# A change to a kernel

A Trainium2 kernel in raw Bass. Each change is traced through the code before it is run; then its result is given, and at the end why.

## The inputs

From the reference program:

~~~python
kernel_name = 'mk_adj_preln_d2_adj_r2_643c5d'
_drawn_inputs = setup_inputs
def setup_inputs(seed: int=0):
    np.random.seed(seed)
    _w = jnp.asarray
    def _rec_inputs():
        import jax
        import jax.numpy as jnp
        _gk = jax.random.key(seed)
        x = -0.000929 + 1 * jax.random.normal(jax.random.fold_in(_gk, 1), (4096, 128), jnp.float32)
        _w = (1.0 + jnp.arange(4096, dtype=jnp.float32)) ** (-0.5)
        _w = _w / _w.mean()
        _pij = jnp.clip(0.00195312 * _w[:, None] * _w[None, :], 0.0, 1.0)
        _a = jax.random.uniform(jax.random.fold_in(_gk, 2), (4096, 4096)) < _pij
        _a = jnp.logical_or(_a, jnp.eye(4096, dtype=bool))
        _af = _a.astype(jnp.float32)
        _af = _af * jax.random.uniform(jax.random.fold_in(_gk, 3), (4096, 4096), jnp.float32, 0.05, 1)
        adj = _af
        return (x, adj)
    x, adj = _rec_inputs()
    def _L0_gnn_setup():
        import jax, jax.numpy as jnp
        import numpy as np
        N, E, D = (4096, 4096, 128)
        key = jax.random.key(seed)
        k1, k2 = jax.random.split(key)
        X = jax.random.normal(k1, (N, D), dtype=jnp.float32)
        H = jax.random.uniform(k2, (N, E), dtype=jnp.float32)
        return {'X': X, 'H': H}
    _L0_gnn_all = _L0_gnn_setup()
    _L0_gnn_in = {k: v for k, v in _L0_gnn_all.items() if k in ()}
    del _L0_gnn_all
    def _L1_gnn_setup():
        import jax, jax.numpy as jnp
        import numpy as np
        N = 8192
        U = 128
        AVG_DEGREE = 32
        key = jax.random.key(seed)
        kx, ka, kw = jax.random.split(key, 3)
        x = jax.random.normal(kx, (N, U), dtype=jnp.float32)
        adj = (jax.random.uniform(ka, (N, N)) < AVG_DEGREE / N).astype(jnp.float32)
        W = jax.random.normal(kw, (U, U), dtype=jnp.float32) * 0.05
        b = jnp.zeros((U,), dtype=jnp.float32)
        return {'x': x, 'adj': adj, 'W': W, 'b': b}
    _L1_gnn_all = _L1_gnn_setup()
    _L1_gnn_in = {k: v for k, v in _L1_gnn_all.items() if k in ('W', 'b')}
    del _L1_gnn_all
    return {'x': x, 'adj': adj, 'L1_gnn_W': _L1_gnn_in['W'], 'L1_gnn_b': _L1_gnn_in['b']}
def setup_inputs(seed=0):
    import zlib
    import numpy as np
    out = dict(_drawn_inputs(seed))
    spreads = {'L1_gnn_b': (0.0, 0.1)}
    factors = {}
    for name, (base, spread) in spreads.items():
        noise = np.random.default_rng([zlib.crc32(name.encode()), seed]).standard_normal(out[name].shape)
        drawn = base * np.exp(spread * noise) if base else spread * noise
        out[name] = jnp.asarray(drawn.astype(out[name].dtype))
    for name, factor in factors.items():
        out[name] = (out[name] * factor).astype(out[name].dtype)
    return out
~~~

## The kernel

This version passes the check below.

~~~python
import concourse.bass as bass
from concourse import mybir
from contextlib import ExitStack
P = 128
N = 4096
NT = N // P
EPS = 1e-5
FLT_MAX = 3.4028234663852886e38
QUARTERS = 4
QC = N // QUARTERS
PAIRS = NT // 2
RAW1 = 4
RING1 = 3
HEAD = ((0, 4), (4, 16), (16, 32))
WHOLE1 = (0, 2, 4, 7, 9, 11, 14)
WHOLE1_FIRST = (0, 1, 2, 3, 4, 5, 7, 9, 11, 14)
SPLIT_ROWS = (6, 8, 10, 12, 13, 15, 1, 3, 5)
SB = 32
BC = QC // (P // SB)
GROUP = 512
GB = GROUP // SB
GROUPS = N // GROUP
UC = 2
QU = 4
QT = QU * UC
WHOLE3 = (0, 3, 6, 8, 11, 14)
SPLIT3 = tuple(j for j in range(QUARTERS * QU) if j not in WHOLE3)
RAW3 = 4
TURN = 5
RING3 = 3
ORDER = (0, 1, 2, 3, 4, 5, 6, 7, 7, 6, 0, 1, 2, 3, 4, 5)
FIRST = ((0, 0), (0, 1), (0, 2), (1, 0), (1, 1), (1, 2), (0, 3), (1, 3))
PIECES = FIRST + tuple((n, q) for n in range(2, 2 * GROUPS) for q in range(QUARTERS))
SWEEP2 = GROUPS * QUARTERS
UNITS3 = QU * len(PIECES)
KEPT = range(SWEEP2, SWEEP2 + RAW3)
SP_BLOCKS, ACT_BLOCKS = (0, 1), (2, 3)
def build(nc, x_in, adj, w_in, b_in, out):
    f32, f32r = mybir.dt.float32, mybir.dt.float32r
    ALU, ACT = mybir.AluOpType, mybir.ActivationFunctionType
    x_tiles = x_in.rearrange("(t p) d -> p t d", p=P)
    adj_tiles = adj.rearrange("(t p) c -> p t c", p=P)
    adj_blocks = adj.rearrange("(t p) c -> p t c", p=SB)
    nodes = "(q b m c) d -> q b c m d"
    x_nodes = x_in.rearrange(nodes, q=QUARTERS, b=P // SB, m=QT, c=SB)
    out_nodes = out.rearrange(nodes, q=QUARTERS, b=P // SB, m=QT, c=SB)
    ctx = ExitStack()
    with ctx:
        def sb(name, shape, dt=f32, into=ctx):
            return into.enter_context(nc.sbuf_tensor(name, shape, dt))
        def ps(name, shape):
            return ctx.enter_context(nc.psum_tensor(name, shape, f32))
        def sem(name):
            return ctx.enter_context(nc.semaphore(name))
        x = sb("x", [P, NT, P])
        ident = sb("ident", [P, P])
        w = sb("w", [P, P])
        bias = sb("bias", [P, P])
        ones = sb("ones", [P, 2])
        consts = sb("consts", [P, 3])
        f2_hi = sb("f2_hi", [P, UC * len(SPLIT3), P], f32r)
        f2_lo = sb("f2_lo", [P, UC * len(SPLIT3), P], f32r)
        f2_w = sb("f2_w", [P, UC * len(WHOLE3), P])
        stats = sb("stats", [P, 16, 6])
        mv = sb("mv", [P, NT, 2])
        norm = sb("norm", [P, 4, NT])
        deg = sb("deg", [P, 5, QT])
        sweep1, sweep2 = ExitStack(), ExitStack()
        raw1 = sb("raw1", [P, RAW1, 2, QC], into=sweep1)
        a_hi = sb("a_hi", [P, RING1, 2, QC], f32r, into=sweep1)
        a_lo = sb("a_lo", [P, RING1, 2, QC], f32r, into=sweep1)
        h = sb("h", [P, NT, P], into=sweep1)
        h_hi = sb("h_hi", [P, 2 * len(SPLIT_ROWS), P], f32r, into=sweep1)
        h_lo = sb("h_lo", [P, 2 * len(SPLIT_ROWS), P], f32r, into=sweep1)
        msgT = sb("msgT", [P, QC], into=sweep1)
        degs = sb("degs", [P, QC], into=sweep1)
        u = sb("u", [P, QT, P], into=sweep1)
        sweep1.close()
        raw3 = {n: sb(f"raw3_{n}", [P, GB, BC], into=sweep2) for n in (1, 2, 3)}
        f3_hi = sb("f3_hi", [P, UC * len(SPLIT3), P], f32r, into=sweep2)
        f3_lo = sb("f3_lo", [P, UC * len(SPLIT3), P], f32r, into=sweep2)
        f3_w = sb("f3_w", [P, UC * len(WHOLE3), P], into=sweep2)
        nT = sb("nT", [P, 2, QC], into=sweep2)
        zs = sb("zs", [P, 2, QT, P], into=sweep2)
        at_hi = sb("at_hi", [P, RING3, UC, GROUP], f32r, into=sweep2)
        at_lo = sb("at_lo", [P, RING3, UC, GROUP], f32r, into=sweep2)
        gap = sb("gap", [P, 3 * 1024], into=sweep2)
        raw3[0] = sb("raw3_0", [P, GB, BC], into=sweep2)
        turned = sb("turned", [P, TURN, UC, GROUP], into=sweep2)
        sweep2.close()
        m_ps = ps("m_ps", [P, QC])
        dg = ps("dg", [P, 2, QC])
        tp = ps("tp", [P, 2, 512])
        x_loaded = [sem(f"x_loaded{b}") for b in range(len(HEAD))]
        nodes_loaded = sem("nodes_loaded")
        w_loaded, b_loaded = sem("w_loaded"), sem("b_loaded")
        consts_set, consts_ready = sem("consts_set"), sem("consts_ready")
        raw1_loaded = [sem(f"raw1_loaded{n}") for n in range(RAW1)]
        mv_ready = sem("mv_ready")
        norm_ready = sem("norm_ready")
        h_ready = sem("h_ready")
        h_lo_ready = sem("h_lo_ready")
        hi1_done, lo1_done = sem("hi1_done"), sem("lo1_done")
        deg_added = sem("deg_added")
        degs_ready = sem("degs_ready")
        p1_done = sem("p1_done")
        half_done = sem("half_done")
        msgT_copied = sem("msgT_copied")
        msg_turned = sem("msg_turned")
        inv_ready = sem("inv_ready")
        u_ready = sem("u_ready")
        relu_done = sem("relu_done")
        h2_ready = sem("h2_ready")
        dve_step, act_step, pool_step = sem("dve_step"), sem("act_step"), sem("pool_step")
        raw3_loaded = [sem(f"raw3_loaded{n}") for n in range(RAW3)]
        t3_done = sem("t3_done")
        hi3_done, lo3_done = sem("hi3_done"), sem("lo3_done")
        m3_done = sem("m3_done")
        n_copied = sem("n_copied")
        xw_done = sem("xw_done")
        z_ready = sem("z_ready")
        x1_split, x1_ready = sem("x1_split"), sem("x1_ready")
        silu_done = sem("silu_done")
        y_ready = sem("y_ready")
        y_out = [sem("y_out0"), sem("y_out1")]
        block = ctx.enter_context(nc.Block())
        def whole1(v):
            return v % PAIRS in (WHOLE1_FIRST if v < PAIRS else WHOLE1)
        splits1 = [v for v in range(QUARTERS * PAIRS) if not whole1(v)]
        def split1(v):
            return splits1.index(v)
        def whole3(unit):
            return PIECES[unit // QU][1] * QU + unit % QU in WHOLE3
        splits3 = [unit for unit in range(UNITS3) if not whole3(unit)]
        def split3(unit):
            return splits3.index(unit)
        def last_unit(n):
            return max(QU * i + QU - 1 for i in range(len(PIECES)) if PIECES[i][0] == n)
        def first_unit(n):
            return min(QU * i for i in range(len(PIECES)) if PIECES[i][0] == n)
        def piece_loads(i):
            return i // RAW3 + (1 if i < SWEEP2 else 0)
        def pair_of(n):
            return n // 2
        def group_after(unit, later):
            ends = [n for n in range(2 * GROUPS) if last_unit(n) == unit - later]
            return ends[0] if ends else None
        def compact(tiles, kind):
            return UC * kind.index(tiles // UC) + tiles % UC
        def split_tiles(q):
            return sum(UC for j in SPLIT3 if j < q * QU)
        def turned_free(eng, unit):
            back = unit - TURN
            if back >= 0:
                if whole3(back):
                    eng.wait_ge(m3_done, back + 1)
                else:
                    eng.wait_ge(lo3_done, split3(back) + 1)
        def raw3_free(eng, i):
            if i in (1, 2, 3):
                eng.wait_ge(p1_done, 62 if i == 1 else 64)
                eng.wait_ge(deg_added, 62 if i == 1 else 64)
            elif i >= RAW3:
                eng.wait_ge(t3_done, QU * (i - RAW3 + 1))
        def load3(eng, i, blocks):
            n, q = PIECES[i]
            rows = slice(ORDER[n] * GB, (ORDER[n] + 1) * GB)
            raw3_free(eng, i)
            for b in blocks:
                eng.dma_start(raw3[i % RAW3][b * SB:(b + 1) * SB],
                              adj_blocks[:, rows, q * QC + b * BC:q * QC + (b + 1) * BC])\
                   .then_inc(raw3_loaded[i % RAW3], 16)
        def turned_nodes(dst, half=None):
            blocks = slice(0, P // SB) if half is None else slice(2 * half, 2 * half + 2)
            return dst.rearrange("p (m b c) -> p b m c", b=P // SB, c=SB)[:, blocks]
        def natural(src):
            return src.rearrange("p (b m c) -> p b m c", m=QT, c=SB)
        @block.sync
        def _(sp):
            def load1(v):
                q, k = v // PAIRS, v % PAIRS
                if v >= RAW1:
                    back = v - RAW1
                    sp.wait_ge(deg_added, back + 1)
                    if whole1(back):
                        sp.wait_ge(p1_done, back + 1)
                    else:
                        sp.wait_ge(lo1_done, split1(back) + 1)
                sp.dma_start(raw1[:, v % RAW1], adj_tiles[:, 2 * k:2 * k + 2, q * QC:(q + 1) * QC])\
                  .then_inc(raw1_loaded[v % RAW1], 16)
            for b, (lo, hi) in enumerate(HEAD):
                sp.dma_start(h[:, lo:hi], x_tiles[:, lo:hi]).then_inc(x_loaded[b], 16)
                load1(b)
            load1(3)
            for q in range(QUARTERS):
                for b in range(P // SB):
                    sp.dma_start(x[b * SB:(b + 1) * SB, q * QT:(q + 1) * QT], x_nodes[q, b]).then_inc(nodes_loaded, 16)
            for v in range(RAW1, QUARTERS * PAIRS):
                load1(v)
            for i in range(len(PIECES)):
                if i not in KEPT:
                    load3(sp, i, SP_BLOCKS)
        @block.tensor
        def _(pe):
            def p1(v):
                q, k = v // PAIRS, v % PAIRS
                pe.wait_ge(raw1_loaded[v % RAW1], 16 * (v // RAW1 + 1))
                if not whole1(v):
                    pe.wait_ge(hi1_done, split1(v) + 1)
                    pe.wait_ge(h_lo_ready, SPLIT_ROWS.index(k) + 1)
                else:
                    pe.wait_ge(h_ready, 2 * k + 2)
                for half in range(2):
                    cols = slice(half * 512, (half + 1) * 512)
                    acc = m_ps[:, cols]
                    if k == 0 and q > 0:
                        pe.wait_ge(msgT_copied, 2 * (q - 1) + half + 1)
                    for i in range(2):
                        first, last = k == 0 and i == 0, k == PAIRS - 1 and i == 1
                        if whole1(v):
                            mm = pe.matmul(acc, h[:, 2 * k + i], raw1[:, v % RAW1, i, cols], start=first, stop=last)
                        else:
                            r, s = 2 * SPLIT_ROWS.index(k) + i, split1(v) % RING1
                            pe.matmul(acc, h_hi[:, r], a_hi[:, s, i, cols], start=first, stop=False)
                            pe.matmul(acc, h_lo[:, r], a_hi[:, s, i, cols], start=False, stop=False)
                    if not whole1(v):
                        pe.wait_ge(lo1_done, split1(v) + 1)
                        for i in range(2):
                            r, s = 2 * SPLIT_ROWS.index(k) + i, split1(v) % RING1
                            mm = pe.matmul(acc, h_hi[:, r], a_lo[:, s, i, cols], start=False,
                                           stop=k == PAIRS - 1 and i == 1)
                    if half == 0 and k == PAIRS - 1:
                        mm.then_inc(half_done, 1)
                mm.then_inc(p1_done, 1)
            def turn_message(q, part):
                if part == 0:
                    pe.wait_ge(degs_ready, q + 1)
                    pe.wait_ge(u_ready, 2 * q)
                    for m in range(QT):
                        mm = pe.matmul(tp[:, 1, m:m + 1], degs[:, m * P:(m + 1) * P],
                                       ones[:, 0:1], start=True, stop=True)
                    mm.then_inc(msg_turned, 1)
                    pe.wait_ge(msgT_copied, 2 * q + 2)
                else:
                    pe.wait_ge(inv_ready, q + 1)
                for m in range(QT // 2):
                    t = part * (QT // 2) + m
                    mm = pe.transpose(tp[:, part, m * P:(m + 1) * P], msgT[:, t * P:(t + 1) * P], ident[:, :])
                mm.then_inc(msg_turned, 1)
            def m3(unit):
                n, q = PIECES[unit // QU]
                j = q * QU + unit % QU
                f_hi, f_lo, f_w = (f2_hi, f2_lo, f2_w) if n < GROUPS else (f3_hi, f3_lo, f3_w)
                acc = dg[:, 0, (n % 2) * 512:(n % 2 + 1) * 512]
                first, last = unit == first_unit(n), unit == last_unit(n)
                if first and n < 2:
                    pe.wait_ge(degs_ready, QUARTERS)
                elif first:
                    pe.wait_ge(n_copied, n - 1)
                if n == 0 and unit % QU == 0:
                    pe.wait_ge(h2_ready, q + 1)
                if n == GROUPS and unit % QU == 0:
                    pe.wait_ge(x1_ready, q + 1)
                if whole3(unit):
                    pe.wait_ge(t3_done, unit + 1)
                    for c in range(UC):
                        mm = pe.matmul(acc, f_w[:, UC * WHOLE3.index(j) + c], turned[:, unit % TURN, c],
                                       start=first and c == 0, stop=last and c == UC - 1)
                else:
                    s, r = split3(unit) % RING3, UC * SPLIT3.index(j)
                    pe.wait_ge(hi3_done, split3(unit) + 1)
                    for c in range(UC):
                        pe.matmul(acc, f_hi[:, r + c], at_hi[:, s, c], start=first and c == 0, stop=False)
                        pe.matmul(acc, f_lo[:, r + c], at_hi[:, s, c], start=False, stop=False)
                    pe.wait_ge(lo3_done, split3(unit) + 1)
                    for c in range(UC):
                        mm = pe.matmul(acc, f_hi[:, r + c], at_lo[:, s, c], start=False, stop=last and c == UC - 1)
                mm.then_inc(m3_done, 1)
            def xw(r):
                pe.wait_ge(n_copied, 2 * r + 2)
                pe.wait_ge(z_ready, r)
                for m in range(QT):
                    mm = pe.matmul(m_ps[:, m * P:(m + 1) * P], nT[:, r % 2, m * P:(m + 1) * P], w[:, :],
                                   start=True, stop=True)
                mm.then_inc(xw_done, 1)
            pe.wait_ge(consts_ready, 1)
            for v in range(QUARTERS * PAIRS):
                p1(v)
                if v >= PAIRS and v % PAIRS == 2:
                    turn_message(v // PAIRS - 1, 0)
                if v >= PAIRS and v % PAIRS == 6:
                    turn_message(v // PAIRS - 1, 1)
            pe.wait_ge(w_loaded, 16)
            for unit in range(UNITS3):
                m3(unit)
                if unit == 2:
                    turn_message(QUARTERS - 1, 0)
                if unit == 6:
                    turn_message(QUARTERS - 1, 1)
                ended = group_after(unit, 4)
                if ended is not None and ended % 2 == 1:
                    xw(pair_of(ended))
            xw(GROUPS - 1)
        @block.scalar
        def _(act):
            act.dma_start(w[:, :], w_in).then_inc(w_loaded, 16)
            act.dma_start(bias[:, :], b_in.rearrange("(a d) -> a d", a=1).to_broadcast([P, P])).then_inc(b_loaded, 16)
            def relu(dst, src, t):
                return act.activation(dst, src, ACT.Relu, bias=norm[:, 3, t:t + 1], scale=norm[:, 2, t:t + 1])
            def head(b):
                act.wait_ge(norm_ready, b + 1)
                for t in range(*HEAD[b]):
                    if t // 2 in SPLIT_ROWS:
                        relu(h_hi[:, 2 * SPLIT_ROWS.index(t // 2) + t % 2], h[:, t], t)
                    relu(h[:, t], h[:, t], t).then_inc(h_ready, 1)
            def hi1(v):
                s = split1(v)
                act.wait_ge(raw1_loaded[v % RAW1], 16 * (v // RAW1 + 1))
                if s >= RING1:
                    act.wait_ge(p1_done, splits1[s - RING1] + 1)
                act.activation(a_hi[:, s % RING1], raw1[:, v % RAW1], ACT.Copy).then_inc(hi1_done, 1)
            def copy_message(q):
                act.wait_ge(msg_turned, 3 * q)
                act.wait_ge(half_done, q + 1)
                act.activation(turned_nodes(msgT[:, :], 0), natural(m_ps[:, 0:512]), ACT.Copy).then_inc(msgT_copied, 1)
                act.wait_ge(p1_done, (q + 1) * PAIRS)
                act.activation(turned_nodes(msgT[:, :], 1), natural(m_ps[:, 512:1024]), ACT.Copy).then_inc(msgT_copied, 1)
            def relu2(q):
                act.wait_ge(norm_ready, len(HEAD) + q + 1)
                act.wait_ge(h2_ready, q)
                for m in range(QT):
                    t = q * QT + m
                    if t // UC in SPLIT3:
                        relu(f2_hi[:, compact(t, SPLIT3)], x[:, t], t)
                        ins = relu(u[:, compact(t, SPLIT3) - split_tiles(q)], x[:, t], t)
                    else:
                        ins = relu(f2_w[:, compact(t, WHOLE3)], x[:, t], t)
                ins.then_inc(relu_done, 1)
            def hi3(unit):
                s = split3(unit)
                act.wait_ge(t3_done, unit + 1)
                if s == 0:
                    act.wait_ge(p1_done, QUARTERS * PAIRS)
                if s >= RING3:
                    act.wait_ge(m3_done, splits3[s - RING3] + 1)
                act.activation(at_hi[:, s % RING3], turned[:, unit % TURN], ACT.Copy).then_inc(hi3_done, 1)
            def copy_n(n):
                r = pair_of(n)
                act.wait_ge(m3_done, last_unit(n) + 1)
                act.wait_ge(xw_done, r - 1) if r >= 2 else None
                half = ORDER[n] % 2
                act.activation(turned_nodes(nT[:, r % 2], half),
                               natural(dg[:, 0, (n % 2) * 512:(n % 2 + 1) * 512]), ACT.Copy).then_inc(n_copied, 1)
            def silu(r):
                act.wait_ge(z_ready, r + 1)
                act.activation(zs[:, r % 2], zs[:, r % 2], ACT.Silu).then_inc(silu_done, 1)
            def x1_hi(r):
                act.wait_ge(silu_done, r + 1)
                for mm in range(QU):
                    j, tiles = r * QU + mm, slice(UC * mm, UC * mm + UC)
                    dst = f3_w if j in WHOLE3 else f3_hi
                    at = UC * (WHOLE3 if j in WHOLE3 else SPLIT3).index(j)
                    ins = act.activation(dst[:, at:at + UC], zs[:, r % 2, tiles], ACT.Copy)
                ins.then_inc(x1_split, 1)
            def store(r):
                q = ORDER[2 * r] // 2
                act.wait_ge(y_ready, r - QUARTERS + 1)
                for b in range(P // SB):
                    act.dma_start(out_nodes[q, b], zs[b * SB:(b + 1) * SB, r % 2]).then_inc(y_out[r % 2], 16)
            head(0)
            head(1)
            hi1(splits1[0])
            head(2)
            for s, v in enumerate(splits1):
                if s > 0:
                    hi1(v)
                if v >= PAIRS and v % PAIRS == 1:
                    copy_message(v // PAIRS - 1)
                if v >= 2 * PAIRS and v % PAIRS == 1:
                    relu2(v // PAIRS - 2)
                if v // PAIRS == QUARTERS - 1 and v % PAIRS == 8:
                    load3(act, 0, ACT_BLOCKS)
            relu2(QUARTERS - 2)
            load3(act, 1, ACT_BLOCKS)
            copy_message(QUARTERS - 1)
            load3(act, 2, ACT_BLOCKS)
            load3(act, 3, ACT_BLOCKS)
            for unit in range(UNITS3):
                if not whole3(unit):
                    hi3(unit)
                i = unit // QU + RAW3 - 1
                if unit % QU == 0 and RAW3 <= i < len(PIECES) and i not in KEPT:
                    load3(act, i, ACT_BLOCKS)
                if unit == 17:
                    relu2(QUARTERS - 1)
                ended = group_after(unit, 4)
                if ended is not None:
                    copy_n(ended)
                ended = group_after(unit, 9)
                if ended is not None and ended % 2 == 1:
                    silu(pair_of(ended))
                    if ended < GROUPS:
                        x1_hi(pair_of(ended))
                ended = group_after(unit, 16)
                if ended is not None and ended % 2 == 1 and ended >= GROUPS:
                    store(pair_of(ended))
            copy_n(2 * GROUPS - 1)
            silu(GROUPS - 1)
            store(GROUPS - 1)
            for r in (0, 1):
                act.wait_ge(y_out[r], 2 * 16 * (P // SB))
        @block.vector
        def _(dve):
            count = [0]
            def step(ins):
                count[0] += 1
                ins.then_inc(dve_step, 1)
                dve.wait_ge(dve_step, count[0])
            def statistics(src, tiles, ready):
                dve.wait_ge(mv_ready, ready)
                for n, t in enumerate(tiles):
                    ins = dve.bn_stats(stats[:, n, :], src[:, t])
                step(ins)
                for n, t in enumerate(tiles):
                    ins = dve.bn_aggr(mv[:, t, :], stats[:, n, :])
                return ins
            def head(b):
                dve.wait_ge(x_loaded[b], 16)
                statistics(h, range(*HEAD[b]), b).then_inc(mv_ready, 1)
            def add_degrees(v):
                src = raw1[:, v % RAW1]
                dve.wait_ge(raw1_loaded[v % RAW1], 16 * (v // RAW1 + 1))
                if v % PAIRS == 0:
                    if v > 0:
                        dve.wait_ge(degs_ready, v // PAIRS)
                    dve.tensor_copy(dg[:, :, :], src).then_inc(deg_added, 1)
                else:
                    dve.wait_ge(deg_added, v)
                    dve.tensor_tensor(dg[:, :, :], src, dg[:, :, :], ALU.add).then_inc(deg_added, 1)
            def sum_degrees(q):
                dve.wait_ge(deg_added, (q + 1) * PAIRS)
                dve.wait_ge(msg_turned, 3 * q)
                total = turned_nodes(degs[:, :])
                step(dve.tensor_copy(total, natural(dg[:, 0, :])))
                dve.tensor_tensor(total, natural(dg[:, 1, :]), total, ALU.add).then_inc(degs_ready, 1)
            def invert(q):
                inv, clamped, finite, inv_deg = (deg[:, n, :] for n in range(4))
                dve.wait_ge(msg_turned, 3 * q + 1)
                step(dve.reciprocal(inv, tp[:, 1, 0:QT]))
                step(dve.tensor_scalar(clamped, inv, -FLT_MAX, FLT_MAX, ALU.max, ALU.min))
                step(dve.tensor_tensor(finite, inv, clamped, ALU.is_equal))
                dve.tensor_tensor(inv_deg, clamped, finite, ALU.mult).then_inc(inv_ready, 1)
            def add_message(q, part):
                dve.wait_ge(msg_turned, 3 * q + 2 + part)
                dve.wait_ge(inv_ready, q + 1)
                if q == 0 and part == 0:
                    dve.wait_ge(nodes_loaded, 16 * QUARTERS * (P // SB))
                for m in range(QT // 2):
                    k = part * (QT // 2) + m
                    row = x[:, q * QT + k, :]
                    ins = dve.scalar_tensor_tensor(out=row, in0=tp[:, part, m * P:(m + 1) * P],
                                                   scalar=deg[:, 3, k:k + 1], in1=row, op0=ALU.mult, op1=ALU.add)
                ins.then_inc(u_ready, 1)
            def node_statistics(q, part):
                dve.wait_ge(u_ready, 2 * q + part + 1)
                k = q * QT + part * (QT // 2)
                ins = statistics(x, range(k, k + QT // 2), len(HEAD) + q)
                if part == 1:
                    ins.then_inc(mv_ready, 1)
            def turn3(unit):
                i, m = unit // QU, unit % QU * UC
                if unit % QU == 0:
                    dve.wait_ge(raw3_loaded[i % RAW3], 16 * (P // SB) * piece_loads(i))
                turned_free(dve, unit)
                src = raw3[i % RAW3][:, :, m * SB:(m + UC) * SB].rearrange("p t (m c) -> p m t c", c=SB)
                dst = turned[:, unit % TURN].rearrange("p m (t r) -> p m t r", r=SB)
                dve.transpose(dst, src).then_inc(t3_done, 1)
            def add_bias(r):
                dve.wait_ge(xw_done, r + 1)
                if r == 0:
                    dve.wait_ge(b_loaded, 16)
                if 2 <= r < QUARTERS + 2:
                    dve.wait_ge(x1_ready, r - 1)
                elif r >= QUARTERS + 2:
                    dve.wait_ge(y_out[r % 2], 16 * (P // SB))
                dve.tensor_tensor(zs[:, r % 2], m_ps[:, :].rearrange("p (t d) -> p t d", d=P),
                                  bias[:, :].rearrange("p (a d) -> p a d", a=1).to_broadcast([P, QT, P]),
                                  ALU.add).then_inc(z_ready, 1)
            def residual(r):
                q = ORDER[2 * r] // 2
                y = zs[:, r % 2]
                dve.wait_ge(silu_done, r + 1)
                dve.tensor_tensor(y, y, x[:, q * QT:(q + 1) * QT, :], ALU.add).then_inc(y_ready, 1)
            head(0)
            head(1)
            for v in range(QUARTERS * PAIRS):
                add_degrees(v)
                if v == 0:
                    head(2)
                q, k = v // PAIRS - 1, v % PAIRS
                if q >= 0:
                    if k == 7:
                        invert(q)
                    if k == 8:
                        add_message(q, 0)
                    if k == 9:
                        node_statistics(q, 0)
                    if k == 11:
                        add_message(q, 1)
                    if k == 12:
                        node_statistics(q, 1)
                if k == PAIRS - 1:
                    sum_degrees(q + 1)
            last = QUARTERS - 1
            for unit in range(UNITS3):
                turn3(unit)
                if unit == 8:
                    invert(last)
                if unit == 9:
                    add_message(last, 0)
                if unit == 10:
                    node_statistics(last, 0)
                if unit == 12:
                    add_message(last, 1)
                if unit == 13:
                    node_statistics(last, 1)
                ended = group_after(unit, 9)
                if ended is not None and ended % 2 == 1:
                    add_bias(pair_of(ended))
                ended = group_after(unit, 14)
                if ended is not None and ended % 2 == 1 and ended >= GROUPS:
                    residual(pair_of(ended))
            add_bias(GROUPS - 1)
            residual(GROUPS - 1)
        @block.gpsimd
        def _(pool):
            for n, value in enumerate((EPS, -1.0, -0.5)):
                pool.memset(consts[:, n:n + 1], value)
            pool.memset(ones[:, :], 1.0)
            pool.memset(ident[:, :], 0.0).then_inc(consts_set, 1)
            pool.wait_ge(consts_set, 1)
            pool.affine_select(out=ident[:, :], in_=ident[:, :], compare_op=ALU.not_equal, fill=1.0,
                               base=0, pattern=[[-1, P]], channel_multiplier=1).then_inc(consts_ready, 1)
            def scale_shift(lo, hi, n):
                eps, minus, power = (consts[:, m:m + 1].to_broadcast([P, hi - lo]) for m in range(3))
                pool.wait_ge(mv_ready, n + 1)
                pool.tensor_tensor(norm[:, 0, lo:hi], mv[:, lo:hi, 1], eps, ALU.add)
                pool.tensor_tensor(norm[:, 1, lo:hi], mv[:, lo:hi, 0], minus, ALU.mult).then_inc(pool_step, 1)
                pool.wait_ge(pool_step, 2 * n + 1)
                pool.tensor_tensor(norm[:, 2, lo:hi], norm[:, 0, lo:hi], power, ALU.pow).then_inc(pool_step, 1)
                pool.wait_ge(pool_step, 2 * n + 2)
                pool.tensor_tensor(norm[:, 3, lo:hi], norm[:, 1, lo:hi], norm[:, 2, lo:hi], ALU.mult)\
                    .then_inc(norm_ready, 1)
            def lo_h(k):
                r = 2 * SPLIT_ROWS.index(k)
                pool.wait_ge(h_ready, 2 * k + 2)
                pool.tensor_tensor(h_lo[:, r:r + 2], h[:, 2 * k:2 * k + 2], h_hi[:, r:r + 2].bitcast(f32),
                                   ALU.subtract).then_inc(h_lo_ready, 1)
            def lo1(v):
                s = split1(v)
                pool.wait_ge(hi1_done, s + 1)
                pool.tensor_tensor(a_lo[:, s % RING1], raw1[:, v % RAW1], a_hi[:, s % RING1].bitcast(f32),
                                   ALU.subtract).then_inc(lo1_done, 1)
            def lo_h2(q):
                tiles = slice(split_tiles(q), split_tiles(q + 1))
                pool.wait_ge(relu_done, q + 1)
                pool.tensor_tensor(f2_lo[:, tiles], u[:, 0:split_tiles(q + 1) - split_tiles(q)],
                                   f2_hi[:, tiles].bitcast(f32), ALU.subtract).then_inc(h2_ready, 1)
            def lo3(unit):
                s = split3(unit)
                pool.wait_ge(hi3_done, s + 1)
                pool.tensor_tensor(at_lo[:, s % RING3], turned[:, unit % TURN], at_hi[:, s % RING3].bitcast(f32),
                                   ALU.subtract).then_inc(lo3_done, 1)
            def lo_x1(r):
                pool.wait_ge(x1_split, r + 1)
                split = [mm for mm in range(QU) if r * QU + mm in SPLIT3]
                for mm in split:
                    at = UC * SPLIT3.index(r * QU + mm)
                    ins = pool.tensor_tensor(f3_lo[:, at:at + UC], zs[:, r % 2, UC * mm:UC * mm + UC],
                                             f3_hi[:, at:at + UC].bitcast(f32), ALU.subtract)
                ins.then_inc(x1_ready, 1)
            for b, (lo, hi) in enumerate(HEAD):
                scale_shift(lo, hi, b)
            for v in splits1:
                q, k = v // PAIRS, v % PAIRS
                if q == 0:
                    lo_h(k)
                if v == splits1[len(SPLIT_ROWS) - 3]:
                    for late in SPLIT_ROWS[6:]:
                        lo_h(late)
                lo1(v)
                if q >= 1 and k == 13:
                    scale_shift((q - 1) * QT, q * QT, len(HEAD) + q - 1)
                if q >= 2 and k == 3:
                    lo_h2(q - 2)
            lo_h2(QUARTERS - 2)
            for unit in range(UNITS3):
                if not whole3(unit):
                    lo3(unit)
                if unit == 15:
                    scale_shift((QUARTERS - 1) * QT, NT, len(HEAD) + QUARTERS - 1)
                if unit == 18:
                    lo_h2(QUARTERS - 1)
                ended = group_after(unit, 10)
                if ended is not None and ended % 2 == 1 and ended < GROUPS:
                    lo_x1(pair_of(ended))
_INS = ["x", "adj", "L1_gnn_W", "L1_gnn_b"]
def kernel(**inputs):
    import numpy as _np
    import concourse.bacc as _bacc
    from concourse import mybir as _mybir
    from concourse.bass_utils import run_bass_kernel_spmd as _run
    nc = _bacc.Bacc("TRN2", target_bir_lowering=False, num_devices=1)
    arrays, args = {}, []
    for name in _INS:
        a = _np.ascontiguousarray(inputs[name])
        arrays[f"in_{name}_dram"] = a
        args.append(nc.dram_tensor(f"in_{name}_dram", a.shape, _mybir.dt.from_np(a.dtype), kind="ExternalInput").ap())
    args.append(nc.dram_tensor("out_dram", (N, P), _mybir.dt.float32, kind="ExternalOutput").ap())
    build(nc, *args)
    r = _run(nc, [arrays], core_ids=[0])
    return r.results[0]["out_dram"]
~~~

## The check

Each version is built for the chip and then run in the instruction-level simulator with its race detector on. The run must end, and the outputs must be finite and agree with the reference within bounds. A version can fail by a data race, a semaphore race, a deadlock, NaN or inf, wrong values, a read of memory that it has not written, or a refusal by the build. The simulator fills memory that was never written with NaN and refuses most reads of bytes that still belong to an earlier tile.

## Change 1, to the kernel above

~~~diff
--- before.py
+++ after.py
@@ -23,11 +23,12 @@
 UC = 2
 QU = 4
 QT = QU * UC
-WHOLE3 = (0, 3, 6, 8, 11, 14)
+WHOLE3 = (0, 3, 6, 9, 12)
+DVE_LO3 = (5, 13)
 SPLIT3 = tuple(j for j in range(QUARTERS * QU) if j not in WHOLE3)
 RAW3 = 4
 TURN = 5
-RING3 = 3
+RING3 = 4
 ORDER = (0, 1, 2, 3, 4, 5, 6, 7, 7, 6, 0, 1, 2, 3, 4, 5)
 FIRST = ((0, 0), (0, 1), (0, 2), (1, 0), (1, 1), (1, 2), (0, 3), (1, 3))
 PIECES = FIRST + tuple((n, q) for n in range(2, 2 * GROUPS) for q in range(QUARTERS))
@@ -74,7 +75,7 @@
         h_lo = sb("h_lo", [P, 2 * len(SPLIT_ROWS), P], f32r, into=sweep1)
         msgT = sb("msgT", [P, QC], into=sweep1)
         degs = sb("degs", [P, QC], into=sweep1)
-        u = sb("u", [P, QT, P], into=sweep1)
+        u = sb("u", [P, QT - UC, P], into=sweep1)
         sweep1.close()
         raw3 = {n: sb(f"raw3_{n}", [P, GB, BC], into=sweep2) for n in (1, 2, 3)}
         f3_hi = sb("f3_hi", [P, UC * len(SPLIT3), P], f32r, into=sweep2)
@@ -84,7 +85,7 @@
         zs = sb("zs", [P, 2, QT, P], into=sweep2)
         at_hi = sb("at_hi", [P, RING3, UC, GROUP], f32r, into=sweep2)
         at_lo = sb("at_lo", [P, RING3, UC, GROUP], f32r, into=sweep2)
-        gap = sb("gap", [P, 3 * 1024], into=sweep2)
+        gap = sb("gap", [P, 512], into=sweep2)
         raw3[0] = sb("raw3_0", [P, GB, BC], into=sweep2)
         turned = sb("turned", [P, TURN, UC, GROUP], into=sweep2)
         sweep2.close()
@@ -114,7 +115,8 @@
         dve_step, act_step, pool_step = sem("dve_step"), sem("act_step"), sem("pool_step")
         raw3_loaded = [sem(f"raw3_loaded{n}") for n in range(RAW3)]
         t3_done = sem("t3_done")
-        hi3_done, lo3_done = sem("hi3_done"), sem("lo3_done")
+        hi3_done = sem("hi3_done")
+        lo3_pool, lo3_dve = sem("lo3_pool"), sem("lo3_dve")
         m3_done = sem("m3_done")
         n_copied = sem("n_copied")
         xw_done = sem("xw_done")
@@ -134,6 +136,16 @@
         splits3 = [unit for unit in range(UNITS3) if not whole3(unit)]
         def split3(unit):
             return splits3.index(unit)
+        def by_dve(unit):
+            return PIECES[unit // QU][1] * QU + unit % QU in DVE_LO3
+        def wait_lo3(eng, unit):
+            mine = [s for s in splits3 if by_dve(s) == by_dve(unit)]
+            eng.wait_ge(lo3_dve if by_dve(unit) else lo3_pool, mine.index(unit) + 1)
+        def lo3(eng, unit):
+            s = split3(unit)
+            eng.wait_ge(hi3_done, s + 1)
+            return eng.tensor_tensor(at_lo[:, s % RING3], turned[:, unit % TURN], at_hi[:, s % RING3].bitcast(f32),
+                                     ALU.subtract)
         def last_unit(n):
             return max(QU * i + QU - 1 for i in range(len(PIECES)) if PIECES[i][0] == n)
         def first_unit(n):
@@ -155,7 +167,7 @@
                 if whole3(back):
                     eng.wait_ge(m3_done, back + 1)
                 else:
-                    eng.wait_ge(lo3_done, split3(back) + 1)
+                    wait_lo3(eng, back)
         def raw3_free(eng, i):
             if i in (1, 2, 3):
                 eng.wait_ge(p1_done, 62 if i == 1 else 64)
@@ -272,7 +284,7 @@
                     for c in range(UC):
                         pe.matmul(acc, f_hi[:, r + c], at_hi[:, s, c], start=first and c == 0, stop=False)
                         pe.matmul(acc, f_lo[:, r + c], at_hi[:, s, c], start=False, stop=False)
-                    pe.wait_ge(lo3_done, split3(unit) + 1)
+                    wait_lo3(pe, unit)
                     for c in range(UC):
                         mm = pe.matmul(acc, f_hi[:, r + c], at_lo[:, s, c], start=False, stop=last and c == UC - 1)
                 mm.then_inc(m3_done, 1)
@@ -514,6 +526,8 @@
             last = QUARTERS - 1
             for unit in range(UNITS3):
                 turn3(unit)
+                if unit > 0 and by_dve(unit - 1):
+                    lo3(dve, unit - 1).then_inc(lo3_dve, 1)
                 if unit == 8:
                     invert(last)
                 if unit == 9:
@@ -566,11 +580,6 @@
                 pool.wait_ge(relu_done, q + 1)
                 pool.tensor_tensor(f2_lo[:, tiles], u[:, 0:split_tiles(q + 1) - split_tiles(q)],
                                    f2_hi[:, tiles].bitcast(f32), ALU.subtract).then_inc(h2_ready, 1)
-            def lo3(unit):
-                s = split3(unit)
-                pool.wait_ge(hi3_done, s + 1)
-                pool.tensor_tensor(at_lo[:, s % RING3], turned[:, unit % TURN], at_hi[:, s % RING3].bitcast(f32),
-                                   ALU.subtract).then_inc(lo3_done, 1)
             def lo_x1(r):
                 pool.wait_ge(x1_split, r + 1)
                 split = [mm for mm in range(QU) if r * QU + mm in SPLIT3]
@@ -595,8 +604,8 @@
                     lo_h2(q - 2)
             lo_h2(QUARTERS - 2)
             for unit in range(UNITS3):
-                if not whole3(unit):
-                    lo3(unit)
+                if not whole3(unit) and not by_dve(unit):
+                    lo3(pool, unit).then_inc(lo3_pool, 1)
                 if unit == 15:
                     scale_shift((QUARTERS - 1) * QT, NT, len(HEAD) + QUARTERS - 1)
                 if unit == 18:
~~~

### Trace

1. The diff, in order.
- WHOLE3 goes from 6 entries to (0, 3, 6, 9, 12), so SPLIT3 has 11. DVE_LO3 = (5, 13) is new. RING3 goes from 3 to 4.
- `u` shrinks from 8 tiles to 6.
- `gap` shrinks from 3072 to 512 floats; `at_hi` and `at_lo` gain a slot.
- `lo3_done` becomes `lo3_pool` and `lo3_dve`, with `by_dve`, `wait_lo3` and a shared `lo3`.
- `turned_free` and `m3` use `wait_lo3`.
- Vector issues `lo3(dve, unit - 1)` after `turn3(unit)`; GpSimd skips those units.

2. `u` with 6 tiles. Split j per quarter: q0 has 1, 2 (4 tiles); q1 has 4, 5, 7 (6); q2 has 8, 10, 11 (6); q3 has 13, 14, 15 (6). `compact(t, SPLIT3) - split_tiles(q)` reaches at most 5, so the index stays within bounds.

3. Space total, bytes per partition. Fixed part: x 16384, ident/w/bias 1536, ones and consts 20, f2_hi and f2_lo 22528, f2_w 5120, stats/mv/norm/deg 1312: 46900. Sweep 2: three raw3 49152, f3_hi and f3_lo 22528, f3_w 5120, nT 8192, zs 8192, at_hi 16384, at_lo 16384, gap 2048, raw3_0 16384, turned 20480: 164864. The sum is 211764, under about 208 KiB. The same sum for the old sizes is 45876 + 165888 = 211764, so the room needed is unchanged.

4. Overlay of the two sweeps. `sweep1.close()` frees the first set, and the second begins at the same base. Relative offsets in sweep 1: raw1 0–32768, a_hi to 57344, a_lo to 81920, h to 98304, h_hi to 107520, h_lo to 116736, msgT to 120832, degs to 124928, u to 128000. Sweep 2 now: raw3_1..3 to 49152, f3_hi to 60416, f3_lo to 71680, f3_w to 76800, nT to 84992, zs to 93184, at_hi to 109568, at_lo to 125952, gap to 128000, raw3_0 from there. In the old layout at_lo ended at 116736 and gap covered 116736–129024, exactly msgT, degs and u. Now at_lo runs across msgT, degs and the first 1024 bytes of u. Are those still live when at_lo is first written?

5. Slots of at_lo, 4096 bytes each: slot 0 109568–113664 (h_lo), slot 1 to 117760 (h_lo and msgT columns 0–255), slot 2 to 121856 (msgT 256–1023 and degs 0–255), slot 3 to 125952 (degs 256–1023 and u tiles 0, 1). Split units start 1, 2, 4, 5, 7, 8, 10, 11, so unit 2 writes slot 1, unit 4 slot 2, unit 5 slot 3.

6. Late readers of msgT and degs. PE runs `if unit == 2: turn_message(QUARTERS - 1, 0)`: it reads `degs[:, m * P:(m + 1) * P]` for eight m, then msgT tiles 0–3; after unit 6 it reads msgT tiles 4–7. These are the last quarter's degrees and message.

7. Unit 2: `m3(2)` waits in `wait_lo3` for lo3_pool 2, and only afterwards does PE reach turn_message(3, 0). So GpSimd has already put unit 2's residual in msgT columns 0–255 when PE transposes them. `copy_message(QUARTERS - 1)` precedes the hi3 loop on ScalarE, so its write is not later. That order is fixed and gives a wrong message for tiles 0 and 1.

8. Unit 4: GpSimd writes slot 2, onto degs 0–255 and msgT 256–1023. Its waits: hi3_done 3, which needs hi3(4), which needs t3_done 5 and p1_done 64; `s >= RING3` is false at s = 2. turn3(4) has back = -1, and raw3_loaded for piece 1 waits only on p1_done 62 and deg_added 62. Nothing in that chain follows PE's reads of degs and msgT in turn_message(3, 0). PE in turn waits there on degs_ready 4, u_ready 6 and msgT_copied 8, none of which follows or precedes lo3(4). The two accesses are unordered.

9. Unit 5 is by Vector: lo3 after turn3(6) writes slot 3 over degs 256–1023. turn3(5) and turn3(6) wait on m3_done 1 and on unit 1's lo3, both ahead of turn_message on PE, so this too is unordered with PE's reads of degs.

10. u, quarter 3. ScalarE's relu2(3) at unit 17 writes u tiles 0–5, after hi3(17). Unit 17 is s = 11, slot 3, j = 5, and is written by Vector after turn3(18), waiting on hi3_done 12 only. relu2(3) follows that increment on ScalarE, so Vector's write and ScalarE's writes to u tiles 0 and 1 are also unordered.

11. New semaphores. Each wait counts only its own engine's units, in `splits3` order; one engine increments each. Units 1, 2, 4 are GpSimd's 1, 2, 3; unit 5 is Vector's 1. The counts agree with the issue order, so no semaphore race appears.

12. Deadlock test. Vector's lo3(5) needs hi3(5), needing t3_done 6, already issued. invert(last) after turn3(8) needs msg_turned 10 from PE after unit 2, and turn3(8) needs m3_done 4, which PE reaches before unit 6. relu2(3) needs norm_ready 7 from GpSimd at unit 15, which needs statistics at unit 13 on Vector. No cycle appears.

13. Operands of the new Vector subtract are SBUF fp32 views starting at partition 0 throughout, with an f32r output as GpSimd used. The Trainium skill's SBUF page says the shared port pair makes one engine block, which costs time only.

14. Weighing. Wrong message values in tiles 0 and 1 follow from step 7 on every schedule, but they appear only at the final comparison. Steps 8 to 10 give accesses that no wait orders, independent of timing, and a race detector meets them during the run. The forecast is a data race on the bytes shared by at_lo with degs and msgT, with wrong values as the runner-up.

Verdict before the run: it fails with a data race (chance of passing: 3 in 100).

### Result

The version read memory that it had not written, or went out of bounds.

~~~text
RuntimeError: Attempt to read data for sbuf tensor degs (id: 26) accessed memory that's potentially conflicting with
  - at_lo (line 51, 
~~~

## Trying a fix

Steps 4 to 9 found it: the message refuses a read of `degs` (id 26) because `at_lo` owns its bytes; the text is cut after line 51. A repair can put something written late over `msgT`, `degs` and `u`; `f3_hi` has exactly their 11264 bytes.

~~~diff
--- before.py
+++ after.py
@@ -79,5 +79,4 @@
         sweep1.close()
         raw3 = {n: sb(f"raw3_{n}", [P, GB, BC], into=sweep2) for n in (1, 2, 3)}
-        f3_hi = sb("f3_hi", [P, UC * len(SPLIT3), P], f32r, into=sweep2)
         f3_lo = sb("f3_lo", [P, UC * len(SPLIT3), P], f32r, into=sweep2)
         f3_w = sb("f3_w", [P, UC * len(WHOLE3), P], into=sweep2)
@@ -87,4 +86,5 @@
         at_lo = sb("at_lo", [P, RING3, UC, GROUP], f32r, into=sweep2)
         gap = sb("gap", [P, 512], into=sweep2)
+        f3_hi = sb("f3_hi", [P, UC * len(SPLIT3), P], f32r, into=sweep2)
         raw3[0] = sb("raw3_0", [P, GB, BC], into=sweep2)
         turned = sb("turned", [P, TURN, UC, GROUP], into=sweep2)
~~~

`at_lo` now ends at 114688 and `f3_hi` covers 116736 to 128000. Its first write follows `silu_done`, hence xw(0), both calls of turn_message(3) and `h2_ready` 4, which ends the reads of `u`. `raw3_0` and the total of 211764 stay put. `at_hi` now covers `h`, and `at_lo` covers `h_hi` and part of `h_lo`, all behind `p1_done` 64. A fault hidden in the split `lo3` counts is the remaining risk, and looks small. Chance of passing: 92 in 100.

The patched version passed the check.

The run confirms that the new order passes the whole check, including the split `lo3` counts; the patched version was not run on a chip. It cures the fault: `f3_hi` is first written after the last reads of `msgT`, `degs` and `u`. It adds no wait, gives up no part of the change, and leaves both the `raw3_0` address and the space total alone. No other place needs mending.

## Why change 1 failed

The rule comes from the check: the simulator refuses most reads of bytes that belong to another tile. `sweep1.close()` lets sweep 2 reuse sweep 1's addresses while the last quarter's `msgT`, `degs` and `u` are still needed. Before the change the unused `gap` lay over all three.

A chip would be harmed too: by the code's waits, unit 2's residual overwrites `msgT` before PE transposes it (not run).

The trace in hindsight. Step 14 chose the wrong kind. One clause of step 8 is false: degs_ready 4, u_ready 6 and msgT_copied 8 all precede lo3(4), since `sum_degrees` and `add_message` come before `turn3(0)` on Vector and `copy_message(QUARTERS - 1)` comes before the `hi3` loop on ScalarE. Its conclusion stands, because no wait orders PE's reads themselves against that write.

Step 14 weighed a data race and wrong values, and no refused read. The check's text, "refuses most reads of bytes that still belong to an earlier tile", says that most such reads stop the run.

Step 7 already had a certain overwrite, with wrong values. Its transpose of `msgT` follows the overwrite on every schedule. In `turn_message` the eight `degs` matmuls precede the transposes, and the unordered `degs` read of steps 8 and 9 was a place for the refusal. It is the one reported: the message names `degs`, and no other read of `degs` can follow the first write of `at_lo`.

The space totals, slot numbers and wait counts of steps 3, 5 and 11 hold on recount. The `u` overlap of step 10 was a further fault of the same layout. The patched version does not have it: `f3_hi` takes those bytes, and its first write follows `silu(0)` and `xw(0)`, hence `h2_ready` 4.

To carry over. When a resized buffer shifts tensors allocated over a closed scope, recompute which old tensors each new one covers and whether their last uses, reads and writes alike, precede its first write to the shared bytes. Most reads that certainly follow the overwrite are refused by this simulator as another tile's bytes, ahead of any comparison of values.
